# Embedding lookups, pairwise dot interactions and a three-layer top MLP

A Trainium2 kernel in raw Bass, and a series of changes to it. Each change is traced through the code, then its result is given.

The kernel handles 2048 samples as 16 tiles of 128: 27 feature slots per sample are laid out transposed, multiplied into pairwise dot products and passed through three dense layers. Twenty-one tables are gathered by indirect DMA, and the five hot tables are looked up as one-hot matmuls against three bf16 parts of each table. The one-hots compare row numbers with `ids_wide`, whose values the tensor engine writes to PSUM in `spread_ids` and the scalar engine copies in with `keep_spread`. `pipeline` runs a `step` per tile on the tensor, vector and scalar engines, with the MLP one tile behind and the lookups one pair of tiles ahead. Counting semaphores order every crossing between engines; the Trainium skill, page "PSUM — Partial Sum Buffer", adds that the scalar and vector queues are strict FIFO and that matmuls start and complete in program order.

## The inputs

The reference program's inputs, by name, type and shape:

~~~text
r_bottom_output: float32 [2048, 128]
ids: int32 [2048, 26]
tbl_0: float32 [1250, 128]
tbl_1: float32 [12500, 128]
tbl_2: float32 [1250, 128]
tbl_3: float32 [12500, 128]
tbl_4: float32 [125000, 128]
tbl_5: float32 [1250, 128]
tbl_6: float32 [1000, 128]
tbl_7: float32 [1250, 128]
tbl_8: float32 [12500, 128]
tbl_9: float32 [1250, 128]
tbl_10: float32 [12500, 128]
tbl_11: float32 [12500, 128]
tbl_12: float32 [1250, 128]
tbl_13: float32 [12500, 128]
tbl_14: float32 [1000, 128]
tbl_15: float32 [12500, 128]
tbl_16: float32 [12500, 128]
tbl_17: float32 [1000, 128]
tbl_18: float32 [1250, 128]
tbl_19: float32 [1250, 128]
tbl_20: float32 [1000, 128]
tbl_21: float32 [1000, 128]
tbl_22: float32 [1250, 128]
tbl_23: float32 [1250, 128]
tbl_24: float32 [1250, 128]
tbl_25: float32 [1250, 128]
W_top1: float32 [479, 512]
b_top1: float32 [512]
W_top2: float32 [512, 256]
b_top2: float32 [256]
W_top3: float32 [256, 1]
~~~

## The kernel

This version passes the check below.

~~~python
import concourse.bass as bass
from concourse import mybir
from contextlib import ExitStack
P = 128
BATCH = 2048
TILES = BATCH // P
D = 128
TABLES = 26
SLOTS = TABLES + 1
PAD = 32
GRP = P // 4
NG = SLOTS - 1
N1, N2 = 512, 256
C1 = N1 // P
PAIRS = SLOTS * (SLOTS - 1) // 2
HALF = SLOTS // 2
CHUNKS = [min(P, PAIRS - P * c) for c in range(-(-PAIRS // P))]
ROUND = 4
GROUPS_PER_STEP = 8
GRAM_STEPS = GRP // GROUPS_PER_STEP
ROWS = 3 * PAD + SLOTS
PAIR = 2 * P
PARTS = 3
def pair_row(f, g):
    return f * SLOTS - f * (f + 1) // 2 + g - f - 1
def w1_pieces():
    runs = [(NG * (HALF - r) - HALF + r, NG - r, pair_row(r, r + 1)) for r in range(HALF + 1)]
    runs += [(NG * (HALF - r) - HALF, r, pair_row(NG - r, NG - r + 1)) for r in range(1, HALF)]
    pieces = []
    for at, count, row in runs:
        while count:
            inside = min(count, P - at % P)
            pieces.append((at // P, at % P, inside, row))
            at, count, row = at + inside, count - inside, row + inside
    return pieces
def rounds_of(slots):
    runs = []
    for k in slots:
        if runs and runs[-1][-1] == k - 1 and len(runs[-1]) < ROUND:
            runs[-1].append(k)
        else:
            runs.append([k])
    rounds = []
    for run in runs:
        if rounds and sum(map(len, rounds[-1])) + len(run) <= ROUND:
            rounds[-1].append(run)
        else:
            rounds.append([run])
    return rounds
def build(nc, bottom, ids, tables, w1, b1, w2, b2, w3, out):
    fp32, bf16, fp16, i16 = mybir.dt.float32, mybir.dt.bfloat16, mybir.dt.float16, mybir.dt.int16
    ALU = mybir.AluOpType
    ACT = mybir.ActivationFunctionType
    hot_rows = min(tbl.shape[0] for tbl in tables)
    hot = [f for f in range(TABLES) if tables[f].shape[0] == hot_rows]
    HOT = len(hot)
    HC = -(-hot_rows // P)
    HP = hot_rows // HC
    assert HC * HP == hot_rows and hot_rows <= 2048
    hot_slots = rounds_of([1 + f for f in hot])
    rounds = rounds_of([k for k in range(SLOTS) if k - 1 not in hot])
    ROUNDS = len(rounds)
    COLUMNS = SLOTS - HOT
    per_bank = ((ROUNDS + 1) // 2, ROUNDS // 2)
    first_column = [sum(len(run) for rnd in rounds[:r] for run in rnd) for r in range(ROUNDS)]
    hot_buffer = [u % 2 if u < HOT - 1 or HOT % 2 == 0 else 2 for u in range(HOT)]
    hot_buffers = max(hot_buffer) + 1
    first_buffer = [u % hot_buffers for u in range(HOT)]
    bottom_v = bottom.rearrange("(p t) d -> p t d", t=TILES)
    ids_v = ids.rearrange("(p t) f -> p t f", t=TILES)
    with ExitStack() as ctx:
        def sb(name, shape, dt=fp32):
            return ctx.enter_context(nc.sbuf_tensor(name, shape, dt))
        def ps(name, shape, dt=fp32):
            return ctx.enter_context(nc.psum_tensor(name, shape, dt))
        def sem(name):
            return ctx.enter_context(nc.semaphore(name))
        ident = sb("ident", [P, P])
        ident_bf = sb("ident_bf", [P, P], bf16)
        ident_fp16 = sb("ident_fp16", [P, P], fp16)
        ids_all = sb("ids_all", [P, TILES, TABLES], mybir.dt.int32)
        ids_hot = sb("ids_hot", [P, HOT, TILES], fp16)
        ids_wide = sb("ids_wide", [P, HOT, BATCH], fp16)
        row_number = sb("row_number", [P, HC], fp16)
        row_wide = sb("row_wide", [P, HC, PAIR], fp16)
        tab_parts = sb("tab_parts", [HP, HOT, PARTS, HC * D], bf16)
        onehot = [sb(f"onehot{k}", [HP, HC, PAIR], bf16) for k in range(hot_buffers)]
        hotT = sb("hotT", [P, HOT, BATCH])
        tab = [hotT[0:HP, u, BATCH - HC * D:BATCH] for u in range(HOT)]
        idx = [sb(f"idx{s}", [P, TABLES], mybir.dt.int32) for s in range(2)]
        X = [sb(f"X{s}", [P, COLUMNS, D]) for s in range(2)]
        XT = [sb(f"XT{s}", [P, P, PAD]) for s in range(2)]
        gram_sb = sb("gram_sb", [P, NG, GRP])
        Z = sb("Z", [P, NG, PAD])
        folded = sb("folded", [P, HALF + 1, NG])
        fill_mask = sb("fill_mask", [P, HALF - 1, HALF - 1])
        ZT = sb("ZT", [P, len(CHUNKS), P])
        bottomT = [sb(f"bottomT{s}", [P, P]) for s in range(2)]
        XT16 = [x[:].rearrange("d p f -> d (p f)").bitcast(i16).rearrange("d (p c) -> d p c", p=P) for x in XT]
        w1_sb = sb("w1_sb", [P, len(CHUNKS) + 1, N1])
        w2_sb = sb("w2_sb", [P, C1, N2])
        b1_sb = sb("b1_sb", [P, C1])
        b2_sb = sb("b2_sb", [P, N2])
        w3_sb = sb("w3_sb", [P, N2])
        h1T = sb("h1T", [P, C1, P])
        h2 = sb("h2", [P, N2])
        prod = sb("prod", [P, N2])
        ysum = sb("ysum", [P, 1])
        y = sb("y", [P, TILES])
        xt_ps = [ps(f"xt_ps{k}", [P, 2 * ROUND, P], bf16) for k in range(2)]
        gram_ps = ps("gram_ps", [P, 2, 512])
        hot_ps = ps("hot_ps", [P, PAIR])
        zt_ps = ps("zt_ps", [P, len(CHUNKS), P])
        h2_ps = zt_ps[:, 0:2, :].rearrange("p c n -> p (c n)")
        h1_ps = [ps(f"h1_ps{k}", [P, 512]) for k in range(2)]
        ids_in = [sem(f"ids_in{s}") for s in range(2)]
        bottom_in = [sem(f"bottom_in{s}") for s in range(2)]
        gathered = [[sem(f"gathered{s}_{r}") for r in range(ROUNDS)] for s in range(2)]
        mask_ones = sem("mask_ones")
        mask_ready = sem("mask_ready")
        folded_high = sem("folded_high")
        folded_all = sem("folded_all")
        bottomt_moved = sem("bottomt_moved")
        ident_zero = sem("ident_zero")
        ident_ready = sem("ident_ready")
        pads_zero = sem("pads_zero")
        w1_in = sem("w1_in")
        w2_in = sem("w2_in")
        vecs_in = sem("vecs_in")
        xt_full = [sem(f"xt_full{k}") for k in range(2)]
        xt_moved = [sem(f"xt_moved{k}") for k in range(2)]
        gram_full = sem("gram_full")
        gram_dve = sem("gram_dve")
        gram_act = sem("gram_act")
        z_ready = sem("z_ready")
        zt_full = sem("zt_full")
        zt_moved = sem("zt_moved")
        h1_full = sem("h1_full")
        h1_moved = sem("h1_moved")
        h2_full = sem("h2_full")
        h2_moved = sem("h2_moved")
        prod_done = sem("prod_done")
        y_ready = sem("y_ready")
        y_out = sem("y_out")
        all_ids_in = sem("all_ids_in")
        ids_hot_ready = sem("ids_hot_ready")
        idents_cast = sem("idents_cast")
        rows_counted = sem("rows_counted")
        rows_wide = sem("rows_wide")
        tab_in = [sem(f"tab_in{u}") for u in range(HOT)]
        tab_cast = [sem(f"tab_cast{k}") for k in range(2)]
        tab_rest = sem("tab_rest")
        tab_last = sem("tab_last")
        wide_full = sem("wide_full")
        wide_moved = sem("wide_moved")
        onehot_ready = sem("onehot_ready")
        hot_full = sem("hot_full")
        hot_moved = sem("hot_moved")
        hot_steps = sem("hot_steps")
        hot_placed = sem("hot_placed")
        load_steps = sem("load_steps")
        gather_steps = sem("gather_steps")
        fold_steps = sem("fold_steps")
        block = ctx.enter_context(nc.Block())
        def slots_of(r):
            return [k for run in rounds[r] for k in run]
        def tables_of(r):
            return [k - 1 for k in slots_of(r) if k > 0]
        moves = [sum(len(rounds[r]) for r in range(k, ROUNDS, 2)) for k in range(2)]
        hot_moves, u0 = [], 0
        for rnd in hot_slots:
            for run in rnd:
                hot_moves.append((u0, run))
                u0 += len(run)
        def moves_before(r):
            return sum(len(rounds[q]) for q in range(r % 2, r, 2))
        def wait(eng, s, value):
            if not (isinstance(value, int) and value <= 0):
                eng.wait_ge(s, value)
        def pipeline(eng, step):
            last = TILES // 2 - 1
            step(0, 0, 0, False, True)
            step(1, 0, 1, True, True)
            with eng.Fori(1, last) as n:
                step(2 * n, n, 0, True, True)
                step(2 * n + 1, n, 1, True, True)
            step(2 * last, last, 0, True, False)
            step(2 * last + 1, last, 1, True, False)
        SPREADS = HOT * TILES // 4
        spread_banks = [gram_ps[:, 0, :], gram_ps[:, 1, :], h1_ps[0][:], h1_ps[1][:]]
        def spreads(u):
            return HOT + u * (SPREADS - HOT) // HOT
        def buffer_of(m, u):
            return onehot[(first_buffer if isinstance(m, int) and m == 0 else hot_buffer)[u]]
        def late_lookup(t, s):
            return s == 0 and not (isinstance(t, int) and t == 0)
        @block.sync
        def _(sp):
            def load_tile(t, s):
                wait(sp, xt_full[1], per_bank[1] * (t - 1))
                sp.sem_inc(load_steps, 1)
                sp.dma_start(idx[s][:], ids_v[:, t, :]).then_inc(ids_in[s], 16)
                sp.dma_start(X[s][:, 0, :], bottom_v[:, t, :]).then_inc(bottom_in[s], 16)
            load_tile(0, 0)
            sp.dma_start(ids_all[:], ids_v).then_inc(all_ids_in, 16)
            for u, f in enumerate(hot):
                sp.dma_start(tab[u], tables[f].rearrange("(p c) d -> p (c d)", p=HP)).then_inc(tab_in[u], 16)
            load_tile(1, 1)
            for c, row, count, w_row in w1_pieces():
                sp.dma_start(w1_sb[row:row + count, c, :], w1[w_row:w_row + count, :]).then_inc(w1_in, 16)
            sp.dma_start(w1_sb[:, len(CHUNKS), :], w1[PAIRS:PAIRS + D, :]).then_inc(w1_in, 16)
            sp.dma_start(w2_sb[:], w2.rearrange("(c p) n -> p c n", c=C1)).then_inc(w2_in, 16)
            for c in range(C1):
                sp.dma_start(b1_sb[:, c:c + 1], b1[P * c:P * (c + 1)].rearrange("(p o) -> p o", o=1)
                             ).then_inc(vecs_in, 16)
            sp.dma_start(b2_sb[:], b2.rearrange("(o n) -> o n", o=1).to_broadcast([P, N2])).then_inc(vecs_in, 16)
            sp.dma_start(w3_sb[:], w3.rearrange("n o -> o n").to_broadcast([P, N2])).then_inc(vecs_in, 16)
            with sp.Fori(1, TILES // 2) as n:
                load_tile(2 * n, 0)
                load_tile(2 * n + 1, 1)
            sp.wait_ge(y_ready, TILES)
            sp.dma_start(out.rearrange("(p t) o -> p (t o)", t=TILES), y[:]).then_inc(y_out, 16)
            sp.wait_ge(y_out, 16)
        w1_loads = 1 + len(w1_pieces())
        @block.gpsimd
        def _(pool):
            def gather(t, n, s):
                pool.wait_ge(ids_in[s], 16 * (n + 1))
                wait(pool, xt_full[1], per_bank[1] * (t - 1))
                pool.sem_inc(gather_steps, 1)
                for r in range(ROUNDS):
                    for f in tables_of(r):
                        column = first_column[r] + slots_of(r).index(1 + f)
                        pool.indirect_dma_start(X[s][:, column, :], None, tables[f],
                                                bass.IndirectOffsetOnAxis(idx[s][:, f:f + 1], 0)
                                                ).then_inc(gathered[s][r], 16)
            pool.memset(ident[:], 0.0).then_inc(ident_zero, 1)
            pool.wait_ge(ident_zero, 1)
            pool.affine_select(out=ident[:], in_=ident[:], compare_op=ALU.not_equal, fill=1.0, base=0,
                               pattern=[[-1, P]], channel_multiplier=1).then_inc(ident_ready, 1)
            pool.memset(fill_mask[:], 1.0).then_inc(mask_ones, 1)
            pool.wait_ge(mask_ones, 1)
            pool.affine_select(out=fill_mask[:], in_=fill_mask[:], compare_op=ALU.is_ge, fill=0.0,
                               base=HALF - 2, pattern=[[-1, HALF - 1], [-1, HALF - 1]], channel_multiplier=0).then_inc(mask_ready, 1)
            pool.iota(row_number[:], pattern=[[1, HC]], base=0, channel_multiplier=HC,
                      allow_small_or_imprecise_dtypes=True).then_inc(rows_counted, 1)
            gather(0, 0, 0)
            gather(1, 0, 1)
            with pool.Fori(1, TILES // 2) as n:
                gather(2 * n, n, 0)
                gather(2 * n + 1, n, 1)
        @block.tensor
        def _(pe):
            def spread_ids(k_from, k_to):
                for k in range(k_from, k_to):
                    u, four = k % HOT, k // HOT
                    wait(pe, wide_moved, k - 3)
                    for j in range(4):
                        t = 4 * four + j
                        mm = pe.matmul(spread_banks[k % 4][:, P * j:P * (j + 1)],
                                       ids_hot[:, u, t:t + 1].to_broadcast([P, P]), ident_fp16[:],
                                       start=True, stop=True)
                    mm.then_inc(wide_full, 1)
            def lookup(m, u, part_from, part_to):
                if part_from == 0:
                    pe.wait_ge(onehot_ready, HOT * m + u + 1)
                    wait(pe, hot_moved, HOT * m + u)
                for k in range(part_from, part_to):
                    part, c = k // HC, k % HC
                    mm = pe.matmul(hot_ps[:], tab_parts[:, u, part, D * c:D * (c + 1)],
                                   buffer_of(m, u)[:, c, :], start=(k == 0), stop=(k == PARTS * HC - 1))
                if part_to == PARTS * HC:
                    mm.then_inc(hot_full, 1)
            def lookup_segment(m, j):
                half = PARTS * HC // 2
                lookup(m, j // 2, half * (j % 2), half * (j % 2 + 1))
            def transposes(t, n, s, r):
                k = r % 2
                if r == 0:
                    pe.wait_ge(bottom_in[s], 16 * (n + 1))
                pe.wait_ge(gathered[s][r], 16 * len(tables_of(r)) * (n + 1))
                wait(pe, xt_moved[k], moves[k] * t + moves_before(r))
                for j in range(len(slots_of(r))):
                    halves = X[s][:, first_column[r] + j, :].bitcast(bf16).rearrange("p (d h) -> p h d", h=2)
                    for h in range(2):
                        mm = pe.transpose(xt_ps[k][:, 2 * j + h, :], halves[:, h, :], ident_bf[:])
                mm.then_inc(xt_full[k], 1)
            def gram(t, s, r):
                if r == 0:
                    pe.wait_ge(xt_moved[0], moves[0] * (t + 1))
                    pe.wait_ge(xt_moved[1], moves[1] * (t + 1))
                    pe.wait_ge(hot_placed, len(hot_moves) * (t + 1))
                for b in range(2):
                    half = 2 * GRAM_STEPS * t + 2 * r + b
                    wait(pe, gram_dve, half - 1)
                    wait(pe, gram_act, half - 1)
                    for k in range(GROUPS_PER_STEP // 2):
                        grp = GROUPS_PER_STEP * r + GROUPS_PER_STEP // 2 * b + k
                        four = XT[s][:, 4 * grp:4 * (grp + 1), :]
                        mm = pe.matmul(gram_ps[0:ROWS, b, k * 4 * NG:(k + 1) * 4 * NG],
                                       four.rearrange("d q f -> d (q f)")[:, 0:ROWS], four[:, :, 1:SLOTS],
                                       start=True, stop=True)
                    mm.then_inc(gram_full, 1)
            def z_transposes(t):
                pe.wait_ge(folded_all, t + 1)
                wait(pe, h2_moved, t)
                pairs = folded[:].rearrange("p r c -> p (r c)")[:, HALF:HALF + PAIRS]
                for c, k in enumerate(CHUNKS):
                    mm = pe.transpose(zt_ps[0:k, c, :], pairs[:, P * c:P * c + k], ident[:])
                mm.then_inc(zt_full, 1)
            def layer1(t, s, c_from, c_to):
                if c_from == 0:
                    pe.wait_ge(w1_in, 16 * w1_loads)
                    pe.wait_ge(bottomt_moved, t + 1)
                    pe.wait_ge(zt_moved, t + 1)
                    wait(pe, h1_moved, C1 * t)
                for c in range(c_from, c_to):
                    outputs = slice(P * c, P * (c + 1))
                    h1_out = h1_ps[c // 2][:, P * (c % 2):P * (c % 2 + 1)]
                    for j, k in enumerate(CHUNKS):
                        pe.matmul(h1_out, w1_sb[0:k, j, outputs], ZT[0:k, j, :], start=(j == 0), stop=False)
                    pe.matmul(h1_out, w1_sb[:, len(CHUNKS), outputs], bottomT[s][:], start=False,
                              stop=True).then_inc(h1_full, 1)
            def layer2(t):
                pe.wait_ge(w2_in, 16)
                for c in range(C1):
                    pe.wait_ge(h1_moved, C1 * t + c + 1)
                    mm = pe.matmul(h2_ps[:, 0:N2], h1T[:, c, :], w2_sb[:, c, :], start=(c == 0), stop=(c == C1 - 1))
                mm.then_inc(h2_full, 1)
            def step(t, n, s, mlp, lookups):
                segments = iter(range(4) if s == 0 else range(4, 2 * HOT - 1))
                last = s == 1 and not lookups
                def segment():
                    if lookups:
                        lookup_segment(n + 1, next(segments))
                first = isinstance(t, int) and t == 0
                if not first:
                    transposes(t, n, s, 0)
                    transposes(t, n, s, 1)
                if late_lookup(t, s):
                    lookup_segment(n, 2 * HOT - 1)
                if s == 1:
                    segment()
                if mlp:
                    z_transposes(t - 1)
                if not first:
                    transposes(t, n, s, 2)
                    transposes(t, n, s, 3)
                if mlp:
                    layer1(t - 1, 1 - s, 0, C1 // 2)
                if not first:
                    transposes(t, n, s, 4)
                    transposes(t, n, s, 5)
                if mlp:
                    layer1(t - 1, 1 - s, C1 // 2, C1)
                segment()
                gram(t, s, 0)
                if mlp and not last:
                    layer2(t - 1)
                gram(t, s, 1)
                segment()
                gram(t, s, 2)
                segment()
                gram(t, s, 3)
                segment()
                if last:
                    layer2(t - 1)
            assert ROUNDS == 6 and GRAM_STEPS == 4 and HOT == 5
            pe.wait_ge(idents_cast, 2)
            pe.wait_ge(ids_hot_ready, HOT)
            pe.wait_ge(pads_zero, 3)
            spread_ids(0, HOT)
            for u in range(HOT):
                pe.wait_ge(tab_cast[0], u + 1)
                pe.wait_ge(tab_cast[1], u + 1)
                pe.wait_ge(tab_last, u + 1)
                lookup(0, u, 0, PARTS * HC)
                if u < HOT - 1:
                    transposes(0, 0, 0, u)
                spread_ids(spreads(u), spreads(u + 1))
            transposes(0, 0, 0, 4)
            transposes(0, 0, 0, 5)
            pe.wait_ge(ident_ready, 1)
            pe.wait_ge(wide_moved, SPREADS)
            pipeline(pe, step)
            z_transposes(TILES - 1)
            layer1(TILES - 1, 1, 0, C1)
            layer2(TILES - 1)
        def move_xt(eng, copy, t, n, s, r):
            k = r % 2
            eng.wait_ge(xt_full[k], per_bank[k] * t + r // 2 + 1)
            wait(eng, gram_full, 2 * GRAM_STEPS * (t - 1))
            j = 0
            for run in rounds[r]:
                m = len(run)
                dst = XT16[s][:, :, 2 * run[0]:2 * (run[0] + m)].rearrange("d (grp q) c -> d c q grp", q=4)
                src = xt_ps[k][:, 2 * j:2 * (j + m), :].bitcast(i16).rearrange("d c (q grp) -> d c q grp", q=4)
                copy(dst, src).then_inc(xt_moved[k], 1)
                j += m
        def move_gram(eng, copy, t, r, quadrants, done, fine):
            for first, banks in ((0, 1), (1, 1)) if fine else ((0, 2),):
                eng.wait_ge(gram_full, 2 * GRAM_STEPS * t + 2 * r + first + banks)
                wait(eng, z_ready, t)
                for q in quadrants:
                    rows = slice(PAD * q, PAD * (q + 1))
                    src = gram_ps[rows, first:first + banks, 0:16 * NG].rearrange("p b (m n) -> p b m n", n=4 * NG)
                    group = GROUPS_PER_STEP * r + GROUPS_PER_STEP // 2 * first
                    dst = gram_sb[rows, :, group:group + GROUPS_PER_STEP // 2 * banks]
                    last = copy(dst.rearrange("p g (b m) -> p b m g", b=banks), src[:, :, :, NG * q:NG * (q + 1)])
                last.then_inc(done, banks)
        @block.vector
        def _(dve):
            copy = nc.vector.tensor_copy
            def z_blocks(t):
                dve.wait_ge(gram_dve, 2 * GRAM_STEPS * (t + 1))
                dve.wait_ge(gram_act, 2 * GRAM_STEPS * (t + 1))
                wait(dve, folded_all, t)
                dve.transpose(Z[:].rearrange("p g f -> p (g f)"),
                              gram_sb[:].rearrange("p g r -> p (g r)")).then_inc(z_ready, 1)
                dve.wait_ge(z_ready, t + 1)
                wait(dve, zt_full, t)
                dve.tensor_copy(folded[:], Z[:, :, HALF::-1].rearrange("p g f -> p f g")).then_inc(folded_high, 1)
                dve.wait_ge(folded_high, t + 1)
                dve.sem_inc(fold_steps, 1)
                first = PAD * (HALF - 1) + HALF + 1 + PAD + 1
                low = Z[:].rearrange("p g f -> p (g f)")[:, first:first + (PAD + 1) * (HALF - 1)]
                dve.copy_predicated(folded[:, 1:HALF, 0:HALF - 1], fill_mask[:].bitcast(mybir.dt.int32),
                                    low.rearrange("p (r c) -> p r c", c=PAD + 1)[:, :, 0:HALF - 1]
                                    ).then_inc(folded_all, 1)
            def one_hot(m, u):
                wait(dve, wide_moved, u + 1 if isinstance(m, int) and m == 0 else SPREADS)
                if isinstance(m, int) and m == 0:
                    wait(dve, hot_full, u + 1 - hot_buffers)
                elif u == 0 and isinstance(m, int) and m == 1:
                    dve.wait_ge(hot_full, HOT)
                else:
                    before = [v for v in range(u) if hot_buffer[v] == hot_buffer[u]]
                    if before:
                        dve.wait_ge(hot_full, HOT * m + before[-1] + 1)
                    else:
                        last = max(v for v in range(HOT) if hot_buffer[v] == hot_buffer[u])
                        wait(dve, hot_full, HOT * (m - 1) + last + 1)
                ids_of = ids_wide[0:HP, u:u + 1, bass.ds(PAIR * m, PAIR)]
                dve.tensor_tensor(buffer_of(m, u)[:], ids_of.to_broadcast([HP, HC, PAIR]),
                                  row_wide[0:HP], ALU.is_equal).then_inc(onehot_ready, 1)
            def move_zt(t):
                dve.wait_ge(zt_full, t + 1)
                wait(dve, h1_full, C1 * t)
                dve.tensor_copy(ZT[:], zt_ps[:]).then_inc(zt_moved, 1)
            def layer3(t):
                dve.wait_ge(h2_full, t + 1)
                wait(dve, prod_done, t)
                dve.tensor_tensor(h2[:], h2_ps[:, 0:N2], b2_sb[:], ALU.add).then_inc(h2_moved, 1)
                dve.wait_ge(h2_moved, t + 1)
                wait(dve, y_ready, t)
                dve.scalar_tensor_tensor(prod[:], h2[:], 0.0, w3_sb[:], ALU.max, ALU.mult,
                                         accum_out=ysum[:]).then_inc(prod_done, 1)
                dve.wait_ge(prod_done, t + 1)
                dve.tensor_copy(y[:, bass.ds(t, 1)], ysum[:]).then_inc(y_ready, 1)
            def step(t, n, s, mlp, lookups):
                if lookups and s == 0:
                    one_hot(n + 1, 0)
                if mlp:
                    move_zt(t - 1)
                if not (isinstance(t, int) and t == 0):
                    move_xt(dve, copy, t, n, s, 2)
                    move_xt(dve, copy, t, n, s, 4)
                if lookups:
                    one_hot(n + 1, (1, 3)[s])
                move_gram(dve, copy, t, 0, (0, 1), gram_dve, not lookups)
                last = s == 1 and not lookups
                if mlp and not last:
                    layer3(t - 1)
                move_gram(dve, copy, t, 1, (0, 1), gram_dve, not lookups)
                if lookups and s == 1:
                    one_hot(n + 1, 4)
                move_gram(dve, copy, t, 2, (0, 1), gram_dve, not lookups)
                if lookups and s == 0:
                    one_hot(n + 1, 2)
                move_gram(dve, copy, t, 3, (0, 1), gram_dve, not lookups)
                z_blocks(t)
                if last:
                    layer3(t - 1)
            for s in range(2):
                dve.memset(XT[s][:, :, SLOTS:PAD], 0.0).then_inc(pads_zero, 1)
            dve.memset(zt_ps[:], 0.0).then_inc(pads_zero, 1)
            dve.wait_ge(ident_ready, 1)
            dve.tensor_copy(ident_fp16[:], ident[:]).then_inc(idents_cast, 1)
            dve.tensor_copy(ident_bf[:], ident[:]).then_inc(idents_cast, 1)
            dve.wait_ge(rows_counted, 1)
            dve.tensor_copy(row_wide[:], row_number[:].rearrange("p (c o) -> p c o", o=1
                                                                 ).to_broadcast([P, HC, PAIR])).then_inc(rows_wide, 1)
            dve.wait_ge(all_ids_in, 16)
            for u, f in enumerate(hot):
                dve.tensor_copy(ids_hot[:, u, :], ids_all[:, :, f]).then_inc(ids_hot_ready, 1)
            dve.wait_ge(rows_wide, 1)
            def after_part0(u):
                dve.wait_ge(tab_cast[0], u + 1)
                dve.tensor_tensor(tab[u], tab[u], tab_parts[:, u, 0, :], ALU.subtract).then_inc(tab_rest, 1)
            after_part0(0)
            for u in range(HOT):
                if u + 1 < HOT:
                    after_part0(u + 1)
                dve.wait_ge(tab_cast[1], u + 1)
                dve.tensor_tensor(tab_parts[:, u, 2, :], tab[u], tab_parts[:, u, 1, :],
                                  ALU.subtract).then_inc(tab_last, 1)
                if u < 3:
                    one_hot(0, u)
            one_hot(0, 3)
            move_xt(dve, copy, 0, 0, 0, 2)
            one_hot(0, 4)
            move_xt(dve, copy, 0, 0, 0, 4)
            dve.wait_ge(mask_ready, 1)
            dve.wait_ge(vecs_in, 16 * (C1 + 2))
            pipeline(dve, step)
            move_zt(TILES - 1)
            layer3(TILES - 1)
        @block.scalar
        def _(act):
            copy = nc.scalar.copy
            def move_bottom(t, s):
                act.wait_ge(xt_moved[0], moves[0] * t + 1)
                wait(act, h1_full, C1 * (t - 1))
                act.copy(bottomT[s][:].rearrange("d (q grp) -> d q grp", q=4),
                         XT[s][:, :, 0].rearrange("d (grp q) -> d q grp", q=4)).then_inc(bottomt_moved, 1)
            def relu_h1(t, c_from, c_to):
                for c in range(c_from, c_to):
                    act.wait_ge(h1_full, C1 * t + c // 2 * 2 + 2)
                    wait(act, h2_full, t)
                    act.activation(h1T[:, c, :], h1_ps[c // 2][:, P * (c % 2):P * (c % 2 + 1)], ACT.Relu,
                                   bias=b1_sb[:, c:c + 1]).then_inc(h1_moved, 1)
            def keep_hot(m, u):
                act.wait_ge(hot_full, HOT * m + u + 1)
                act.sem_inc(hot_steps, 1)
                act.copy(hotT[:, u, bass.ds(PAIR * m, PAIR)], hot_ps[:]).then_inc(hot_moved, 1)
            def place_hot(t, n, s):
                act.wait_ge(hot_moved, HOT * (n + 1))
                wait(act, gram_full, 2 * GRAM_STEPS * (t - 1))
                act.sem_inc(hot_steps, 1)
                for u0, run in hot_moves:
                    dst = XT[s][:, :, run[0]:run[0] + len(run)].rearrange("d (grp q) c -> d c q grp", q=4)
                    src = hotT[:, u0:u0 + len(run), bass.ds(P * t, P)].rearrange("d c (q grp) -> d c q grp", q=4)
                    act.copy(dst, src).then_inc(hot_placed, 1)
            def step(t, n, s, mlp, lookups):
                first = isinstance(t, int) and t == 0
                if not first:
                    move_xt(act, copy, t, n, s, 0)
                    move_xt(act, copy, t, n, s, 1)
                if late_lookup(t, s):
                    keep_hot(n, HOT - 1)
                if not first:
                    move_xt(act, copy, t, n, s, 3)
                place_hot(t, n, s)
                if mlp:
                    relu_h1(t - 1, 0, C1 // 2)
                if not first:
                    move_xt(act, copy, t, n, s, 5)
                move_bottom(t, s)
                if mlp:
                    relu_h1(t - 1, C1 // 2, C1)
                if lookups and s == 1:
                    keep_hot(n + 1, 2)
                move_gram(act, copy, t, 0, (2, 3), gram_act, not lookups)
                move_gram(act, copy, t, 1, (2, 3), gram_act, not lookups)
                if lookups and s == 0:
                    keep_hot(n + 1, 0)
                move_gram(act, copy, t, 2, (2, 3), gram_act, not lookups)
                if lookups and s == 1:
                    keep_hot(n + 1, 3)
                move_gram(act, copy, t, 3, (2, 3), gram_act, not lookups)
                if lookups and s == 0:
                    keep_hot(n + 1, 1)
            def part0(u):
                act.wait_ge(tab_in[u], 16)
                act.copy(tab_parts[:, u, 0, :], tab[u]).then_inc(tab_cast[0], 1)
            def keep_spread(k):
                act.wait_ge(wide_full, k + 1)
                u, four = k % HOT, k // HOT
                act.copy(ids_wide[:, u, 4 * P * four:4 * P * (four + 1)], spread_banks[k % 4]
                         ).then_inc(wide_moved, 1)
            part0(0)
            part0(1)
            keep_spread(0)
            for u in range(HOT):
                act.wait_ge(tab_rest, u + 1)
                act.copy(tab_parts[:, u, 1, :], tab[u]).then_inc(tab_cast[1], 1)
                if u + 2 < HOT:
                    part0(u + 2)
                if u + 1 < HOT:
                    keep_spread(u + 1)
            for u in range(HOT):
                keep_hot(0, u)
                if u in (0, 1, 3):
                    move_xt(act, copy, 0, 0, 0, u)
                for k in range(spreads(u), spreads(u + 1)):
                    keep_spread(k)
            move_xt(act, copy, 0, 0, 0, 5)
            act.wait_ge(vecs_in, 16 * (C1 + 2))
            pipeline(act, step)
            relu_h1(TILES - 1, 0, C1)
_INS = (["r_bottom_output", "ids"] + [f"tbl_{f}" for f in range(TABLES)]
        + ["W_top1", "b_top1", "W_top2", "b_top2", "W_top3"])
def kernel(**inputs):
    import numpy as _np
    import concourse.bacc as _bacc
    from concourse import mybir as _mybir
    from concourse.bass_utils import run_bass_kernel_spmd as _run
    nc = _bacc.Bacc("TRN2", target_bir_lowering=False, num_devices=1)
    arrays, dram = {}, {}
    for name in _INS:
        a = _np.ascontiguousarray(inputs[name])
        arrays[f"in_{name}_dram"] = a
        dram[name] = nc.dram_tensor(f"in_{name}_dram", a.shape, _mybir.dt.from_np(a.dtype),
                                    kind="ExternalInput").ap()
    out = nc.dram_tensor("out_0_dram", (BATCH, 1), _mybir.dt.float32, kind="ExternalOutput").ap()
    build(nc, dram["r_bottom_output"], dram["ids"], [dram[f"tbl_{f}"] for f in range(TABLES)],
          dram["W_top1"], dram["b_top1"], dram["W_top2"], dram["b_top2"], dram["W_top3"], out)
    r = _run(nc, [arrays], core_ids=[0])
    return r.results[0]["out_0_dram"]
~~~

## The check

Each version is built for the chip and then run in the instruction-level simulator with its race detector on. The run must end, and the outputs must be finite and agree with the reference within bounds. A version can fail by a data race (a PSUM bank conflict among them), a semaphore race, a deadlock, NaN or inf, wrong values, a read of memory that it has not written, or a refusal by the build. The simulator fills memory that was never written with NaN and refuses most reads of bytes that still belong to an earlier tile.

## Change 1, to the kernel above

~~~diff
--- before.py
+++ after.py
@@ -428,7 +428,7 @@
                                     low.rearrange("p (r c) -> p r c", c=PAD + 1)[:, :, 0:HALF - 1]
                                     ).then_inc(folded_all, 1)
             def one_hot(m, u):
-                wait(dve, wide_moved, u + 1 if isinstance(m, int) and m == 0 else SPREADS)
+                dve.wait_ge(wide_moved, SPREADS if not isinstance(m, int) else HOT if m == 1 else u + 1)
                 if isinstance(m, int) and m == 0:
                     wait(dve, hot_full, u + 1 - hot_buffers)
                 elif u == 0 and isinstance(m, int) and m == 1:
~~~

The change replaces the `wide_moved` wait in `one_hot`: a symbolic `m` still waits for `SPREADS`, `m == 1` now waits for `HOT`, and any other integer `m` waits for `u + 1`. Two things are to be checked: whether the first `HOT` spreads fill every column of `ids_wide` that `one_hot(1, u)` reads, and whether each `m` that reaches `one_hot` gets a wait covering its own columns.

`keep_spread(k)` takes `u, four = k % HOT, k // HOT`, writes `ids_wide[:, u, 4 * P * four:4 * P * (four + 1)]`, 512 columns, and adds one to `wide_moved`. `HOT` is 5, so k = 0 to 4 has `four` = 0 and fills columns 0 to 511 for every u. `one_hot(1, u)` reads `bass.ds(PAIR * m, PAIR)`, columns 256 to 511. The scalar engine issues the copies in k order on a FIFO queue, so a count of 5 means that those five blocks are written. Copies 5 to 19, which can still be running, write columns from 512 upward.

The prologue passes m = 0 and reads columns 0 to 255 of one u; `u + 1` covers copy k = u. Steps 0 and 1 pass n = 0, hence m = 1. Inside `Fori` m is symbolic and runs from 2 to 7, and `SPREADS`, 20, covers all 2048 columns. Steps 14 and 15 have `lookups` false. The one-hot buffers keep their own `hot_full` waits, with `dve.wait_ge(hot_full, HOT)` ahead of the first write for m = 1.

Verdict: it passes the check.

Result: the version passed the check.

## Change 2, to the kernel above

~~~diff
--- before.py
+++ after.py
@@ -504,11 +504,11 @@
                 dve.wait_ge(tab_cast[1], u + 1)
                 dve.tensor_tensor(tab_parts[:, u, 2, :], tab[u], tab_parts[:, u, 1, :],
                                   ALU.subtract).then_inc(tab_last, 1)
-                if u < 3:
+                if u < hot_buffers:
                     one_hot(0, u)
-            one_hot(0, 3)
+            for u in range(hot_buffers, HOT):
+                one_hot(0, u)
             move_xt(dve, copy, 0, 0, 0, 2)
-            one_hot(0, 4)
             move_xt(dve, copy, 0, 0, 0, 4)
             dve.wait_ge(mask_ready, 1)
             dve.wait_ge(vecs_in, 16 * (C1 + 2))
~~~

The change bounds the early `one_hot(0, u)` calls by `hot_buffers` and issues all the remaining ones before `move_xt(dve, copy, 0, 0, 0, 2)`. Two things are to be checked: whether the `hot_full` wait in `one_hot(0, 4)` covers the last read of the `onehot` buffer it overwrites, and whether the tensor engine can reach that `hot_full` count while the move of round 2 is still outstanding.

`hot_buffers` is 3 and `first_buffer` is [0, 1, 2, 0, 1]. `one_hot(0, 4)` therefore writes `onehot[1]`, whose earlier reader is `lookup(0, 1)`. `wait(dve, hot_full, u + 1 - hot_buffers)` asks for 2, and the second increment belongs to the last matmul of `lookup(0, 1)`. Matmuls complete in program order, so all reads of that buffer are over. `one_hot(0, 3)` asks for 1 and overwrites `onehot[0]` after `lookup(0, 0)`.

The tensor engine's order is `lookup(0, 0)`, transposes of round 0, spreads 5 to 7, `lookup(0, 1)`, round 1, spreads 8 to 10, `lookup(0, 2)`, round 2. In this stretch, through `lookup(0, 1)`, its waits are for loads and gathers, `tab_cast` and `tab_last` at 2, `onehot_ready` at 2, `hot_moved` at 1 and `wide_moved` at 4. The vector engine's table loop and the scalar engine's casts, `keep_spread(3)` and `keep_hot(0, 0)` supply them; round 0 has a zero `xt_moved` threshold. The round 2 move itself waits for `xt_full[0]` at 2, which comes after `lookup(0, 2)`, so `hot_full` reaches 2 with that move outstanding.

Verdict: it passes the check.

Result: the version passed the check.

## Change 3, on top of change 1

This one passes the check and is taken as given; some later changes start from it.

~~~diff
--- before.py
+++ after.py
@@ -177,9 +177,10 @@
         def wait(eng, s, value):
             if not (isinstance(value, int) and value <= 0):
                 eng.wait_ge(s, value)
-        def pipeline(eng, step):
+        def pipeline(eng, step, after_first=lambda: None):
             last = TILES // 2 - 1
             step(0, 0, 0, False, True)
+            after_first()
             step(1, 0, 1, True, True)
             with eng.Fori(1, last) as n:
                 step(2 * n, n, 0, True, True)
@@ -187,9 +188,11 @@
             step(2 * last, last, 0, True, False)
             step(2 * last + 1, last, 1, True, False)
         SPREADS = HOT * TILES // 4
-        spread_banks = [gram_ps[:, 0, :], gram_ps[:, 1, :], h1_ps[0][:], h1_ps[1][:]]
-        def spreads(u):
-            return HOT + u * (SPREADS - HOT) // HOT
+        hot_banks = [bank[:, 0:PAIR] for bank in [hot_ps] + h1_ps]
+        def spread_bank(k):
+            return gram_ps[:, k % 2, :] if k < HOT else h1_ps[k % 2][:]
+        def bank_of(m, u):
+            return hot_banks[u % len(hot_banks) if isinstance(m, int) and m == 0 else 0]
         def buffer_of(m, u):
             return onehot[(first_buffer if isinstance(m, int) and m == 0 else hot_buffer)[u]]
         def late_lookup(t, s):
@@ -254,20 +257,20 @@
             def spread_ids(k_from, k_to):
                 for k in range(k_from, k_to):
                     u, four = k % HOT, k // HOT
-                    wait(pe, wide_moved, k - 3)
+                    wait(pe, wide_moved, k - 1)
                     for j in range(4):
                         t = 4 * four + j
-                        mm = pe.matmul(spread_banks[k % 4][:, P * j:P * (j + 1)],
+                        mm = pe.matmul(spread_bank(k)[:, P * j:P * (j + 1)],
                                        ids_hot[:, u, t:t + 1].to_broadcast([P, P]), ident_fp16[:],
                                        start=True, stop=True)
                     mm.then_inc(wide_full, 1)
             def lookup(m, u, part_from, part_to):
                 if part_from == 0:
                     pe.wait_ge(onehot_ready, HOT * m + u + 1)
-                    wait(pe, hot_moved, HOT * m + u)
+                    wait(pe, hot_moved, u + 1 - len(hot_banks) if isinstance(m, int) and m == 0 else HOT * m + u)
                 for k in range(part_from, part_to):
                     part, c = k // HC, k % HC
-                    mm = pe.matmul(hot_ps[:], tab_parts[:, u, part, D * c:D * (c + 1)],
+                    mm = pe.matmul(bank_of(m, u), tab_parts[:, u, part, D * c:D * (c + 1)],
                                    buffer_of(m, u)[:, c, :], start=(k == 0), stop=(k == PARTS * HC - 1))
                 if part_to == PARTS * HC:
                     mm.then_inc(hot_full, 1)
@@ -371,18 +374,20 @@
             pe.wait_ge(pads_zero, 3)
             spread_ids(0, HOT)
             for u in range(HOT):
+                if u == 0:
+                    transposes(0, 0, 0, 0)
+                    transposes(0, 0, 0, 1)
                 pe.wait_ge(tab_cast[0], u + 1)
                 pe.wait_ge(tab_cast[1], u + 1)
                 pe.wait_ge(tab_last, u + 1)
                 lookup(0, u, 0, PARTS * HC)
-                if u < HOT - 1:
-                    transposes(0, 0, 0, u)
-                spread_ids(spreads(u), spreads(u + 1))
+                if u == HOT - 2:
+                    transposes(0, 0, 0, 2)
+                    transposes(0, 0, 0, 3)
             transposes(0, 0, 0, 4)
             transposes(0, 0, 0, 5)
-            pe.wait_ge(ident_ready, 1)
-            pe.wait_ge(wide_moved, SPREADS)
-            pipeline(pe, step)
+            pe.wait_ge(hot_moved, HOT)
+            pipeline(pe, step, lambda: spread_ids(HOT, SPREADS))
             z_transposes(TILES - 1)
             layer1(TILES - 1, 1, 0, C1)
             layer2(TILES - 1)
@@ -532,7 +537,7 @@
             def keep_hot(m, u):
                 act.wait_ge(hot_full, HOT * m + u + 1)
                 act.sem_inc(hot_steps, 1)
-                act.copy(hotT[:, u, bass.ds(PAIR * m, PAIR)], hot_ps[:]).then_inc(hot_moved, 1)
+                act.copy(hotT[:, u, bass.ds(PAIR * m, PAIR)], bank_of(m, u)).then_inc(hot_moved, 1)
             def place_hot(t, n, s):
                 act.wait_ge(hot_moved, HOT * (n + 1))
                 wait(act, gram_full, 2 * GRAM_STEPS * (t - 1))
@@ -576,7 +581,7 @@
             def keep_spread(k):
                 act.wait_ge(wide_full, k + 1)
                 u, four = k % HOT, k // HOT
-                act.copy(ids_wide[:, u, 4 * P * four:4 * P * (four + 1)], spread_banks[k % 4]
+                act.copy(ids_wide[:, u, 4 * P * four:4 * P * (four + 1)], spread_bank(k)
                          ).then_inc(wide_moved, 1)
             part0(0)
             part0(1)
@@ -590,13 +595,16 @@
                     keep_spread(u + 1)
             for u in range(HOT):
                 keep_hot(0, u)
-                if u in (0, 1, 3):
+                if u < 2:
                     move_xt(act, copy, 0, 0, 0, u)
-                for k in range(spreads(u), spreads(u + 1)):
-                    keep_spread(k)
+                if u == HOT - 2:
+                    move_xt(act, copy, 0, 0, 0, 3)
             move_xt(act, copy, 0, 0, 0, 5)
             act.wait_ge(vecs_in, 16 * (C1 + 2))
-            pipeline(act, step)
+            def keep_spreads():
+                for k in range(HOT, SPREADS):
+                    keep_spread(k)
+            pipeline(act, step, keep_spreads)
             relu_h1(TILES - 1, 0, C1)
 _INS = (["r_bottom_output", "ids"] + [f"tbl_{f}" for f in range(TABLES)]
         + ["W_top1", "b_top1", "W_top2", "b_top2", "W_top3"])
~~~

## Change 4, on top of change 2

~~~diff
--- before.py
+++ after.py
@@ -428,7 +428,7 @@
                                     low.rearrange("p (r c) -> p r c", c=PAD + 1)[:, :, 0:HALF - 1]
                                     ).then_inc(folded_all, 1)
             def one_hot(m, u):
-                wait(dve, wide_moved, u + 1 if isinstance(m, int) and m == 0 else SPREADS)
+                dve.wait_ge(wide_moved, SPREADS if not isinstance(m, int) else HOT if m == 1 else u + 1)
                 if isinstance(m, int) and m == 0:
                     wait(dve, hot_full, u + 1 - hot_buffers)
                 elif u == 0 and isinstance(m, int) and m == 1:
~~~

The change makes `one_hot` choose its `wide_moved` threshold by `m`: `SPREADS` when symbolic, `HOT` when 1, and `u + 1` for any other integer. Two things are to be checked: whether 0 and 1 are the only integer values of `m` passed to `one_hot`, and whether `wide_moved` at `HOT` implies that the `ids_wide` columns from `PAIR` to `2 * PAIR` are written for every `u`.

The vector engine's prologue calls `one_hot(0, u)` in two loops that take u from 0 to 4. Calls inside `step` pass `n + 1`. `pipeline` hands n = 0 to `step(0, 0, 0, False, True)` and `step(1, 0, 1, True, True)`, which gives m = 1 for u = 0 to 4. Under `eng.Fori(1, last)` n is a loop value, so `isinstance(m, int)` is false and the threshold is `SPREADS`. The two closing steps have `lookups` False. The integers are 0 and 1, and m = 0 keeps the `u + 1` of the version it starts from.

`wide_moved` has one source, `keep_spread`, run by the scalar engine in k order on a FIFO queue. Copies 0 to 4 have `k // HOT` = 0 and `k % HOT` = 0 to 4, each filling columns 0 to 511 of its u. A count of 5 thus covers columns 256 to 511 everywhere, and copies 5 to 19 write columns 512 and above. The earlier start endangers no one-hot buffer either: `one_hot(1, 0)` waits for `hot_full` at `HOT`, when all five first lookups have finished reading.

Verdict: it passes the check.

Result: the version passed the check.

## Change 5, on top of change 3

~~~diff
--- before.py
+++ after.py
@@ -177,10 +177,9 @@
         def wait(eng, s, value):
             if not (isinstance(value, int) and value <= 0):
                 eng.wait_ge(s, value)
-        def pipeline(eng, step, after_first=lambda: None):
+        def pipeline(eng, step):
             last = TILES // 2 - 1
             step(0, 0, 0, False, True)
-            after_first()
             step(1, 0, 1, True, True)
             with eng.Fori(1, last) as n:
                 step(2 * n, n, 0, True, True)
@@ -189,6 +188,8 @@
             step(2 * last + 1, last, 1, True, False)
         SPREADS = HOT * TILES // 4
         hot_banks = [bank[:, 0:PAIR] for bank in [hot_ps] + h1_ps]
+        def late_spreads(r):
+            return [HOT + (SPREADS - HOT) * i // GRAM_STEPS for i in (r, r + 1)]
         def spread_bank(k):
             return gram_ps[:, k % 2, :] if k < HOT else h1_ps[k % 2][:]
         def bank_of(m, u):
@@ -356,15 +357,14 @@
                     transposes(t, n, s, 5)
                 if mlp:
                     layer1(t - 1, 1 - s, C1 // 2, C1)
-                segment()
-                gram(t, s, 0)
-                if mlp and not last:
-                    layer2(t - 1)
-                gram(t, s, 1)
-                segment()
-                gram(t, s, 2)
-                segment()
-                gram(t, s, 3)
+                for r in range(GRAM_STEPS):
+                    if r != 1:
+                        segment()
+                    elif mlp and not last:
+                        layer2(t - 1)
+                    gram(t, s, r)
+                    if first:
+                        spread_ids(*late_spreads(r))
                 segment()
                 if last:
                     layer2(t - 1)
@@ -377,17 +377,15 @@
                 if u == 0:
                     transposes(0, 0, 0, 0)
                     transposes(0, 0, 0, 1)
+                if u >= HOT - 2:
+                    transposes(0, 0, 0, 2 * (u - HOT + 3))
+                    transposes(0, 0, 0, 2 * (u - HOT + 3) + 1)
                 pe.wait_ge(tab_cast[0], u + 1)
                 pe.wait_ge(tab_cast[1], u + 1)
                 pe.wait_ge(tab_last, u + 1)
                 lookup(0, u, 0, PARTS * HC)
-                if u == HOT - 2:
-                    transposes(0, 0, 0, 2)
-                    transposes(0, 0, 0, 3)
-            transposes(0, 0, 0, 4)
-            transposes(0, 0, 0, 5)
             pe.wait_ge(hot_moved, HOT)
-            pipeline(pe, step, lambda: spread_ids(HOT, SPREADS))
+            pipeline(pe, step)
             z_transposes(TILES - 1)
             layer1(TILES - 1, 1, 0, C1)
             layer2(TILES - 1)
@@ -509,11 +507,11 @@
                 dve.wait_ge(tab_cast[1], u + 1)
                 dve.tensor_tensor(tab_parts[:, u, 2, :], tab[u], tab_parts[:, u, 1, :],
                                   ALU.subtract).then_inc(tab_last, 1)
-                if u < 3:
+                if u < hot_buffers:
                     one_hot(0, u)
-            one_hot(0, 3)
+            for u in range(hot_buffers, HOT):
+                one_hot(0, u)
             move_xt(dve, copy, 0, 0, 0, 2)
-            one_hot(0, 4)
             move_xt(dve, copy, 0, 0, 0, 4)
             dve.wait_ge(mask_ready, 1)
             dve.wait_ge(vecs_in, 16 * (C1 + 2))
@@ -546,6 +544,10 @@
                     dst = XT[s][:, :, run[0]:run[0] + len(run)].rearrange("d (grp q) c -> d c q grp", q=4)
                     src = hotT[:, u0:u0 + len(run), bass.ds(P * t, P)].rearrange("d c (q grp) -> d c q grp", q=4)
                     act.copy(dst, src).then_inc(hot_placed, 1)
+            def after_gram(t, r):
+                if isinstance(t, int) and t == 0:
+                    for k in range(*late_spreads(r)):
+                        keep_spread(k)
             def step(t, n, s, mlp, lookups):
                 first = isinstance(t, int) and t == 0
                 if not first:
@@ -570,9 +572,11 @@
                 if lookups and s == 0:
                     keep_hot(n + 1, 0)
                 move_gram(act, copy, t, 2, (2, 3), gram_act, not lookups)
+                after_gram(t, 2)
                 if lookups and s == 1:
                     keep_hot(n + 1, 3)
                 move_gram(act, copy, t, 3, (2, 3), gram_act, not lookups)
+                after_gram(t, 3)
                 if lookups and s == 0:
                     keep_hot(n + 1, 1)
             def part0(u):
@@ -597,14 +601,10 @@
                 keep_hot(0, u)
                 if u < 2:
                     move_xt(act, copy, 0, 0, 0, u)
-                if u == HOT - 2:
-                    move_xt(act, copy, 0, 0, 0, 3)
-            move_xt(act, copy, 0, 0, 0, 5)
+                if u >= HOT - 3 and u < HOT - 1:
+                    move_xt(act, copy, 0, 0, 0, 2 * (u - HOT + 3) + 3)
             act.wait_ge(vecs_in, 16 * (C1 + 2))
-            def keep_spreads():
-                for k in range(HOT, SPREADS):
-                    keep_spread(k)
-            pipeline(act, step, keep_spreads)
+            pipeline(act, step)
             relu_h1(TILES - 1, 0, C1)
 _INS = (["r_bottom_output", "ids"] + [f"tbl_{f}" for f in range(TABLES)]
         + ["W_top1", "b_top1", "W_top2", "b_top2", "W_top3"])
~~~

The change moves the late spreads into the first step after each `gram`, adds `after_gram` calls on the scalar engine after `move_gram` rounds 2 and 3, and reorders the first tile's transposes, one-hots and moves. Two things are to be checked: whether every `wide_moved` count that `spread_ids` waits for is reachable, and whether the reordered `transposes` and `move_xt` calls can all proceed through `xt_moved`.

`late_spreads` gives the bounds 5, 8, 12, 16 and 20, so after `gram(t, s, 0)` of the first tile the tensor engine runs spreads 5, 6 and 7. `wait(pe, wide_moved, k - 1)` asks for 4, 5 and 6. The scalar prologue's copies 0 to 4 bring `wide_moved` to 5. The next copy on the scalar queue is `keep_spread(12)`, the first of `after_gram(t, 2)`, because `after_gram` is called with 2 and 3 only.

Spread 7 therefore holds the tensor engine in front of `gram(t, s, 1)`, with `gram_full` at 2. The scalar engine has passed `move_gram` of round 0 and stands at round 1, which needs `gram_full` at 4; the vector engine stands at the same count. `keep_spread(12)` lies behind that wait and also needs `wide_full` at 13, which is 7. The circle is closed.

The first tile's moves do proceed: round 2 needs the scalar engine's round 0 move, behind `hot_full` at 1, and round 4 needs the vector engine's round 2 move, behind `hot_full` at 2; rounds 3 and 5 need the scalar engine's moves of rounds 1 and 3, behind `hot_full` at 2 and 3.

Verdict: it deadlocks.

Result: the version deadlocked.

~~~text
DeadlockException: Deadlock detected!
simulate(): machine quiescent with 19 timeline(s) still parked — deadlock:
  core 0 I-126: parked on SemWait { wait: SyncWait { sync_type: semaphore, id: 128, ant_name: Some("xt_full1"), wait_mode: sem_ge_reg, wait_value: None, wait_reg: Some("SP_tmp_123") }, receive_overhead_ns: 0 }
  core 0 I-1961: parked on SemWait { wait: SyncWait { sync_type: semaphore, id: 131, ant_name: Some("gram_full"), wait_mode: sem_ge_imm, wait_value: Some(4), wait_reg: None }, receive_overhead_ns: 7 }
  core 0 I-1962: parked on DeviceAcquire { device: Engine { engine: DVE, component: WAIT_STAGE }, role: OTHER, parts: DeviceParts { mask: 65535, mode: 0 } }
  core 0 I-1964: parked on DeviceAcquire { device: Engine { engine: DVE, component: WAIT_STAGE }, role: OTHER, parts: DeviceParts { mask: 65535, mode: 0 } }
[cut]
~~~

## Change 6, on top of change 3

~~~diff
--- before.py
+++ after.py
@@ -177,10 +177,9 @@
         def wait(eng, s, value):
             if not (isinstance(value, int) and value <= 0):
                 eng.wait_ge(s, value)
-        def pipeline(eng, step, after_first=lambda: None):
+        def pipeline(eng, step):
             last = TILES // 2 - 1
             step(0, 0, 0, False, True)
-            after_first()
             step(1, 0, 1, True, True)
             with eng.Fori(1, last) as n:
                 step(2 * n, n, 0, True, True)
@@ -189,6 +188,8 @@
             step(2 * last + 1, last, 1, True, False)
         SPREADS = HOT * TILES // 4
         hot_banks = [bank[:, 0:PAIR] for bank in [hot_ps] + h1_ps]
+        def late_spreads(r):
+            return [HOT + (SPREADS - HOT) * i // GRAM_STEPS for i in (r, r + 1)]
         def spread_bank(k):
             return gram_ps[:, k % 2, :] if k < HOT else h1_ps[k % 2][:]
         def bank_of(m, u):
@@ -356,15 +357,14 @@
                     transposes(t, n, s, 5)
                 if mlp:
                     layer1(t - 1, 1 - s, C1 // 2, C1)
-                segment()
-                gram(t, s, 0)
-                if mlp and not last:
-                    layer2(t - 1)
-                gram(t, s, 1)
-                segment()
-                gram(t, s, 2)
-                segment()
-                gram(t, s, 3)
+                for r in range(GRAM_STEPS):
+                    if r != 1:
+                        segment()
+                    elif mlp and not last:
+                        layer2(t - 1)
+                    gram(t, s, r)
+                    if first:
+                        spread_ids(*late_spreads(r))
                 segment()
                 if last:
                     layer2(t - 1)
@@ -377,17 +377,15 @@
                 if u == 0:
                     transposes(0, 0, 0, 0)
                     transposes(0, 0, 0, 1)
+                if u >= HOT - 2:
+                    transposes(0, 0, 0, 2 * (u - HOT + 3))
+                    transposes(0, 0, 0, 2 * (u - HOT + 3) + 1)
                 pe.wait_ge(tab_cast[0], u + 1)
                 pe.wait_ge(tab_cast[1], u + 1)
                 pe.wait_ge(tab_last, u + 1)
                 lookup(0, u, 0, PARTS * HC)
-                if u == HOT - 2:
-                    transposes(0, 0, 0, 2)
-                    transposes(0, 0, 0, 3)
-            transposes(0, 0, 0, 4)
-            transposes(0, 0, 0, 5)
             pe.wait_ge(hot_moved, HOT)
-            pipeline(pe, step, lambda: spread_ids(HOT, SPREADS))
+            pipeline(pe, step)
             z_transposes(TILES - 1)
             layer1(TILES - 1, 1, 0, C1)
             layer2(TILES - 1)
@@ -509,11 +507,11 @@
                 dve.wait_ge(tab_cast[1], u + 1)
                 dve.tensor_tensor(tab_parts[:, u, 2, :], tab[u], tab_parts[:, u, 1, :],
                                   ALU.subtract).then_inc(tab_last, 1)
-                if u < 3:
+                if u < hot_buffers:
                     one_hot(0, u)
-            one_hot(0, 3)
+            for u in range(hot_buffers, HOT):
+                one_hot(0, u)
             move_xt(dve, copy, 0, 0, 0, 2)
-            one_hot(0, 4)
             move_xt(dve, copy, 0, 0, 0, 4)
             dve.wait_ge(mask_ready, 1)
             dve.wait_ge(vecs_in, 16 * (C1 + 2))
@@ -546,6 +544,10 @@
                     dst = XT[s][:, :, run[0]:run[0] + len(run)].rearrange("d (grp q) c -> d c q grp", q=4)
                     src = hotT[:, u0:u0 + len(run), bass.ds(P * t, P)].rearrange("d c (q grp) -> d c q grp", q=4)
                     act.copy(dst, src).then_inc(hot_placed, 1)
+            def after_gram(t, r):
+                if isinstance(t, int) and t == 0:
+                    for k in range(*late_spreads(r)):
+                        keep_spread(k)
             def step(t, n, s, mlp, lookups):
                 first = isinstance(t, int) and t == 0
                 if not first:
@@ -566,13 +568,17 @@
                 if lookups and s == 1:
                     keep_hot(n + 1, 2)
                 move_gram(act, copy, t, 0, (2, 3), gram_act, not lookups)
+                after_gram(t, 0)
                 move_gram(act, copy, t, 1, (2, 3), gram_act, not lookups)
+                after_gram(t, 1)
                 if lookups and s == 0:
                     keep_hot(n + 1, 0)
                 move_gram(act, copy, t, 2, (2, 3), gram_act, not lookups)
+                after_gram(t, 2)
                 if lookups and s == 1:
                     keep_hot(n + 1, 3)
                 move_gram(act, copy, t, 3, (2, 3), gram_act, not lookups)
+                after_gram(t, 3)
                 if lookups and s == 0:
                     keep_hot(n + 1, 1)
             def part0(u):
@@ -597,14 +603,10 @@
                 keep_hot(0, u)
                 if u < 2:
                     move_xt(act, copy, 0, 0, 0, u)
-                if u == HOT - 2:
-                    move_xt(act, copy, 0, 0, 0, 3)
-            move_xt(act, copy, 0, 0, 0, 5)
+                if u >= HOT - 3 and u < HOT - 1:
+                    move_xt(act, copy, 0, 0, 0, 2 * (u - HOT + 3) + 3)
             act.wait_ge(vecs_in, 16 * (C1 + 2))
-            def keep_spreads():
-                for k in range(HOT, SPREADS):
-                    keep_spread(k)
-            pipeline(act, step, keep_spreads)
+            pipeline(act, step)
             relu_h1(TILES - 1, 0, C1)
 _INS = (["r_bottom_output", "ids"] + [f"tbl_{f}" for f in range(TABLES)]
         + ["W_top1", "b_top1", "W_top2", "b_top2", "W_top3"])
~~~

The change interleaves the late spreads with the first step's four `gram` rounds, with an `after_gram` call following each `move_gram`, and reorders the first tile's transposes, one-hots and moves. Two things are to be checked: whether `spread_ids` and `keep_spread` advance together through `wide_full` and `wide_moved` without a circular wait, and whether `layer1(0, ...)` writes `h1_ps` only after the last `keep_spread` has read it.

`late_spreads` assigns spreads 5 to 7, 8 to 11, 12 to 15 and 16 to 19 to the four rounds, and `after_gram(t, r)` issues the same copies after `move_gram` of round r. Spread k waits for `wide_moved` at k - 1, which is copy k - 2; copy k waits for `wide_full` at k + 1, which is spread k. In round 1, spread 11 needs copy 9, and copy 9 needs `gram_full` at 4 and spread 9, both already issued. `keep_hot(n + 1, 0)` follows copy 11 and needs `hot_full` at 6, from round 2's `segment()`, which the tensor engine reaches after spread 11. Round 3's segment needs `hot_moved` at 6, from that `keep_hot`. Each wait points backward, so no circle forms.

Copies 18 and 19 are the last `keep_spread` reads of `h1_ps`. On the scalar FIFO queue `keep_hot(n + 1, 1)` follows them and makes the seventh `hot_moved` increment. In step 1 the tensor engine starts `lookup(1, 2)`, which waits for `hot_moved` at `HOT * m + u` = 7, before `layer1(0, ...)`. Its writes therefore follow every `keep_spread` read.

Verdict: it passes the check.

Result: the version passed the check.
